# A change to a kernel

A Trainium2 kernel in raw Bass. Each change is traced through the code before it is run; then its result is given, and at the end why.

## The inputs

From the reference program:

~~~python
kernel_name = 'mk_perceiver_d2_seqx_r8_8d0760'
~~~

The reference program's inputs, by name, type and shape:

~~~text
x: float32 [32, 64, 256]
ctx_512: float32 [32, 1601, 64]
L0_xattn_Wq: float32 [256, 256]
L0_xattn_Wkv_expand: float32 [512, 64]
L0_xattn_Wout: float32 [256, 256]
L0_attn_Wq: float32 [256, 256]
L0_attn_bq: float32 [256]
L0_attn_Wk: float32 [256, 256]
L0_attn_bk: float32 [256]
L0_attn_Wv: float32 [256, 256]
L0_attn_bv: float32 [256]
L0_attn_Wo: float32 [256, 256]
L0_attn_bo: float32 [256]
L0_ffn_w1: float32 [1024, 256]
L0_ffn_w2: float32 [256, 1024]
L1_xattn_Wq: float32 [2048, 256]
L1_xattn_w_kc_q: float32 [16, 128, 192]
L1_xattn_w_kc_kv: float32 [16, 128, 64]
L1_xattn_W_qr: float32 [16, 192, 64]
L1_xattn_W_kr: float32 [16, 64, 64]
L1_xattn_Wo: float32 [256, 2048]
L1_attn_Wq: float32 [256, 256]
L1_attn_Wk: float32 [256, 256]
L1_attn_Wv: float32 [256, 256]
L1_attn_Wo: float32 [256, 256]
L1_ffn_gate_w: float32 [16, 256]
L1_ffn_sgate_w: float32 [1, 256]
L1_ffn_w13: float32 [16, 352, 256]
L1_ffn_w2: float32 [16, 256, 176]
L1_ffn_shared_gate_up_w: float32 [1408, 256]
L1_ffn_shared_down_w: float32 [256, 704]
~~~

## The kernel

This version passes the check below. Parts that the changes do not touch are left out, as marked.

~~~python
# ... lines 1 to 5 stand in the diff
F32 = mybir.dt.float32
F32R = mybir.dt.float32r
BF16 = mybir.dt.bfloat16
ALU = mybir.AluOpType
ACT = mybir.ActivationFunctionType
AX = mybir.AxisListType
P = 128
B, S, D = 32, 64, 256
NT = B * S // P
DC = D // P
H, DH = 16, 16
NP = H // 2
SLOTS = 2
ROUNDS = NT // SLOTS
EPS = 1e-5
SK = 1601
DCX = 64
FF = 1024
ROUND = 1.5 * 2.0 ** 23
LOWEST = -(2.0 - 2.0 ** -7) * 2.0 ** 127
LEAD = 2
class Steps:
    def __init__(self, engine, sem):
        self.engine, self.sem, self.base, self.n = engine, sem, 0, 0
    def start(self, base):
        self.base, self.n = base, 0
    def each(self, make):
        for g in range(SLOTS):
            last = make(g)
        self.done(last)
    def done(self, instruction):
        instruction.then_inc(self.sem, 1)
        self.n += 1
        self.engine.wait_ge(self.sem, self.base + self.n)
def rounds(engine, first, order, start=lambda r: None):
    for stage in first:
        for g in range(SLOTS):
            stage(0, g)
    with engine.Fori(0, ROUNDS - 1) as r:
        start(r)
        for stage, ahead in order:
            for g in range(SLOTS):
                stage(r + 1 if ahead else r, g)
    start(ROUNDS - 1)
    for stage, ahead in order:
        for g in range(SLOTS):
            if not ahead:
                stage(ROUNDS - 1, g)
def staggered(engine, first, body, start=lambda r: None):
    def at(r, g, ahead):
# ... lines 56 to 68 stand in the diff
                    stage(*at(r, g, ahead))
def small_attention(nc, sb, pb, sem, kind, name, w, x_all, const, nth, steps_before):
    ident, identb, maskb, head4, onesbd = (const[k] for k in ("ident", "identb", "maskb", "head4", "onesbd"))
    G = range(SLOTS)
    before = nth * NT
    stats = [sb(f"{name}_stats{g}", [P, 6]) for g in G]
    mv = [sb(f"{name}_mv{g}", [P, 3]) for g in G]
    rstd = [sb(f"{name}_rstd{g}", [P, 1]) for g in G]
    xn = [sb(f"{name}_xn{g}", [P, D]) for g in G]
    xnT = [sb(f"{name}_xnT{g}", [P, DC, P]) for g in G]
    qT = [sb(f"{name}_qT{g}", [P, DC, P]) for g in G]
    kbd = [sb(f"{name}_kbd{g}", [P, DC, 4, P]) for g in G]
    vbd = [sb(f"{name}_vbd{g}", [P, 2, NP, 2 * DH]) for g in G]
    prob = [sb(f"{name}_prob{g}", [P, H, S]) for g in G]
    rmax = [sb(f"{name}_rmax{g}", [P, H]) for g in G]
    probT = [sb(f"{name}_probT{g}", [P, NP, P]) for g in G]
    rden = [sb(f"{name}_rden{g}", [P, D]) for g in G]
    headsT = [sb(f"{name}_headsT{g}", [P, DC, P]) for g in G]
    front = [pb(f"{name}_front{g}", [P, 512]) for g in G]
    vps = [pb(f"{name}_v{g}", [P, 2, D]) for g in G]
    score = [pb(f"{name}_score{g}", [P, 2, 512]) for g in G]
    if kind == "context":
        ctxT = [sb(f"{name}_ctxT{g}", [DCX, P]) for g in G]
    if kind == "bias":
        added = sb(f"{name}_added", [P, D])
        bk4 = sb(f"{name}_bk4", [P, DC, 4])
    if kind == "rope":
        qk = [sb(f"{name}_qk{g}", [P, 2 * D]) for g in G]
        t1 = [sb(f"{name}_t1{g}", [P, 2 * D]) for g in G]
        t2 = [sb(f"{name}_t2{g}", [P, 2 * D]) for g in G]
    s_var = sem("attention_variance")
    s_rstd = sem("attention_rstd")
    s_xn = sem("attention_normalised")
    s_xT = sem("attention_x_turned")
    s_xTc = sem("attention_xT_kept")
    s_ctx = sem("attention_ctx_tile")
    s_qk = sem("attention_qk_made")
    s_v = sem("attention_v_made")
    s_qkc = sem("attention_qk_kept")
    s_vc = sem("attention_v_kept")
    s_qkT = sem("attention_qk_turned")
    s_kbd = sem("attention_k_spread")
    s_sc = sem("attention_scores")
    s_shift = sem("attention_shifted")
    s_exp = sem("attention_exp")
    s_pT = sem("attention_probs_turned")
    s_pTc = sem("attention_probT_kept")
    s_o = sem("attention_heads_made")
    s_on = sem("attention_heads_scaled")
    s_y = sem("attention_out_made")
    s_x = sem("attention_x_updated")
    s_zero = sem("attention_zeros_set")
    s_bo = sem("attention_bias_made")
    s_boc = sem("attention_bias_kept")
# ... lines 123 to 130 stand in the diff
        return r * SLOTS + before + g + 1
    def two_before(r, g):
        return LEAD + r * SLOTS + before + g - 1
    with nc.Block() as block:
        @block.gpsimd
        def _(pool):
            for g in G:
                pool.memset(vbd[g][:, :, :, :], 0.0).then_inc(s_zero, 1)
            if kind == "bias":
                pool.wait_ge(s_boc, 1)
            with pool.Fori(0, ROUNDS) as r:
                for g in G:
                    if kind == "context":
                        pool.wait_ge(s_qk, two_before(r, g))
                        pool.wait_ge(s_v, two_before(r, g))
                        pool.tensor_copy(ctxT[g][:, :], w["ctx"][:, bass.ds((r * SLOTS + g) * P, P)])\
                            .then_inc(s_ctx, 1)
                    pool.wait_ge(s_var, upto(r, g))
                    pool.tensor_tensor(rstd[g][:, :], mv[g][:, 1:2], const["minus_half"][:, 0:1], ALU.pow)\
                        .then_inc(s_rstd, 1)
                    if kind == "bias":
                        x = x_all[:, bass.ds(r * SLOTS + g, 1), :]
                        pool.wait_ge(s_xn, upto(r, g))
                        pool.tensor_tensor(x, x, added[:, :].unsqueeze(1), ALU.add).then_inc(s_xb, 1)
        @block.tensor
        def _(pe):
            if nth == 0:
                pe.sem_inc(s_qk, LEAD)
                pe.sem_inc(s_v, LEAD)
            def turn_x(r, g):
                pe.wait_ge(s_xn, upto(r, g))
                if not is_first(r):
                    pe.wait_ge(s_kbd, upto(r - 1, g))
                for c in range(DC):
# ... lines 165 to 170 stand in the diff
                        last = pe.matmul(front[g][:, :], xnT[g][:, c, :], w["qk"][:, c, :],
                                         start=(c == 0), stop=(c == DC - 1))
                elif kind == "bias":
                    for o in range(2 * DC):
                        for c in range(DC):
                            last = pe.matmul(front[g][:, o * P:(o + 1) * P], w["qk"][:, c, o * P:(o + 1) * P],
                                             xnT[g][:, c, :], start=(c == 0), stop=(c == DC - 1))
                else:
                    pe.wait_ge(s_ctx, upto(r, g))
                    for o in range(DC):
                        for c in range(DC):
                            pe.matmul(front[g][:, o * P:(o + 1) * P], w["q"][:, c, o * P:(o + 1) * P],
                                      xnT[g][:, c, :], start=(c == 0), stop=(c == DC - 1))
                    for o in range(DC):
                        last = pe.matmul(front[g][:, D + o * P:D + (o + 1) * P], w["k"][:, o * P:(o + 1) * P],
                                         ctxT[g][:, :], start=True, stop=True)
                last.then_inc(s_qk, 1)
            def project_v(r, g):
                for b in range(2):
                    if kind == "context":
                        for half in range(2):
                            o = vps[g][S * half:S * half + S, b, 0:P]
                            last = pe.matmul(o, ctxT[g][:, b * S:(b + 1) * S], w["v"][:, half, :],
                                             start=True, stop=True)
                    else:
                        for c in range(DC):
                            for half in range(2):
                                o = vps[g][S * half:S * half + S, b, 0:P]
                                last = pe.matmul(o, xnT[g][:, c, b * S:(b + 1) * S], w["v"][:, c, half, :],
                                                 start=(c == 0), stop=(c == DC - 1))
                last.then_inc(s_v, 1)
            def turn_qk(r, g):
                pe.wait_ge(s_qkc, r * SLOTS + g + 1)
                for c in range(2 * DC):
# ... lines 205 to 211 stand in the diff
                              start=True, stop=False, skip_group_check=True)
                for c in range(DC):
                    for u in range(2):
                        rows = slice(S * u, S * u + S)
                        for b in range(2):
                            last = pe.matmul(score[g][S * b:S * b + S, u, c * D:(c + 1) * D],
                                             qT[g][rows, c, b * S:(b + 1) * S], kbd[g][rows, c, :, b * S:(b + 1) * S],
                                             start=False, stop=(c == DC - 1), skip_group_check=True)
                last.then_inc(s_sc, 1)
            def turn_probs(r, g):
                pe.wait_ge(s_exp, upto(r, g))
                for j in range(NP):
                    last = pe.transpose(score[g][:, j // 4, (j % 4) * P:(j % 4 + 1) * P],
                                        prob[g][:, 2 * j:2 * j + 2, :], ident[:, :])
                last.then_inc(s_pT, 1)
            def values(r, g):
                pe.wait_ge(s_pTc, upto(r, g))
                for c in range(DC):
                    for b in range(2):
                        for i in range(4):
                            j = 4 * (i // 2) + 2 * c + i % 2
                            pe.matmul(score[g][32 * i:32 * i + 32, 0, c * P + b * S:c * P + (b + 1) * S],
                                      vbd[g][:, b, j, :], probT[g][:, j, b * S:(b + 1) * S], start=True, stop=True)
                    for i in range(4):
                        j = 4 * (i // 2) + 2 * c + i % 2
                        last = pe.matmul(score[g][32 * i:32 * i + 32, 0, D + c * P:D + (c + 1) * P],
# ... lines 238 to 246 stand in the diff
            if kind == "bias":
                for c in range(DC):
                    last = pe.matmul(front[0][:, 0:D], w["bv"][:, c:c + 1].broadcast_to([P, P]), w["o"][:, c, :],
                                     start=(c == 0), stop=(c == DC - 1))
                last.then_inc(s_bo, 1)
# ... lines 252 to 264 stand in the diff
            def keep_xT(r, g):
                act.wait_ge(s_xT, upto(r, g))
                act.copy(xnT[g][:, :, :], front[g][:, 0:D]).then_inc(s_xTc, 1)
            def keep_v(r, g):
                act.wait_ge(s_v, LEAD + upto(r, g))
                if is_first(r):
                    act.wait_ge(s_zero, SLOTS * (nth + 1))
                v = vps[g][:, :, 0:P].rearrange("p b (j d) -> p b j d", d=DH)
                act.copy(vbd[g][0:S, :, :, 0:DH], v[0:S, :, :, :])
                act.copy(vbd[g][S:P, :, :, DH:2 * DH], v[S:P, :, :, :]).then_inc(s_vc, 1)
            def keep_qk(r, g):
                if kind == "rope":
                    act.wait_ge(s_qkT, r * SLOTS + g + 1)
                else:
                    act.wait_ge(s_qk, LEAD + upto(r, g))
                if kind == "bias":
                    if is_first(r) and g == 0:
                        act.wait_ge(s_boc, 1)
                    for c in range(DC):
                        act.activation(qT[g][:, c, :], front[g][:, c * P:(c + 1) * P], ACT.Identity,
                                       bias=w["bq"][:, c:c + 1])
                    for c in range(DC):
                        for i in range(4):
                            last = act.activation(kbd[g][:, c, i, :], front[g][:, D + c * P:D + (c + 1) * P],
                                                  ACT.Identity, bias=bk4[:, c, i:i + 1], scale=head4[:, i:i + 1])
                else:
                    act.copy(qT[g][:, :, :], front[g][:, 0:D])
                    kT = front[g][:, D:2 * D].rearrange("p (c t) -> p c t", c=DC)
                    for i in range(4):
                        last = act.activation(kbd[g][:, :, i, :], kT, ACT.Identity, scale=head4[:, i:i + 1])
                last.then_inc(s_kbd, 1)
            def exps(r, g):
                act.wait_ge(s_shift, upto(r, g))
                act.activation(prob[g][:, :, :], prob[g][:, :, :], ACT.Exp, scale=DH ** -0.5).then_inc(s_exp, 1)
            def keep_probT(r, g):
                act.wait_ge(s_pT, upto(r, g))
                act.copy(probT[g][:, 0:4, :], score[g][:, 0, :])
                act.copy(probT[g][:, 4:8, :], score[g][:, 1, :]).then_inc(s_pTc, 1)
            if kind == "rope":
                staggered(act, ((keep_xT, 0), (keep_xT, 1), (keep_qk, 0), (keep_qk, 1), (keep_v, 0), (keep_v, 1),
                                (keep_xT, 2), (exps, 0)),
                          ((keep_probT, 0), (keep_xT, 3), (exps, 1), (keep_qk, 2), (keep_v, 2)))
            else:
                staggered(act, ((keep_xT, 0), (keep_xT, 1), (keep_qk, 0), (keep_v, 0), (keep_qk, 1), (keep_v, 1),
                                (exps, 0)),
                          ((keep_probT, 0), (keep_xT, 2), (exps, 1), (keep_qk, 2), (keep_v, 2)))
        @block.vector
        def _(dve):
            step = Steps(dve, s_dve)
            if nth == 0:
                dve.sem_inc(s_x, LEAD)
            if kind == "bias":
                dve.tensor_tensor(bk4[:, :, :], w["bk"][:, :].unsqueeze(2).broadcast_to([P, DC, 4]),
                                  head4[:, :].unsqueeze(1).broadcast_to([P, DC, 4]), ALU.mult)
                dve.wait_ge(s_bo, 1)
                dve.tensor_tensor(added[:, :], front[0][:, 0:D], w["bo"][:, :], ALU.add).then_inc(s_boc, 1)
            def gather(r, g):
                x = x_all[:, bass.ds(r * SLOTS + g, 1), :]
                step.done(dve.bn_stats(stats[g][:, :], x))
                dve.memset(mv[0][:, 2:3], 0.0)
                step.done(dve.bn_aggr(mv[g][:, 0:2], stats[g][:, :]))
                dve.tensor_scalar(mv[g][:, 1:2], mv[g][:, 1:2], EPS, None, ALU.add).then_inc(s_var, 1)
            def normalise(r, g):
                x = x_all[:, bass.ds(r * SLOTS + g, 1), :]
                dve.wait_ge(s_rstd, upto(r, g))
                if not is_first(r):
                    dve.wait_ge(s_xT, upto(r - 1, g))
                dve.tensor_scalar(xn[g][:, :], x, mv[g][:, 0:1], rstd[g][:, 0:1], ALU.subtract, ALU.mult)\
                    .then_inc(s_xn, 1)
            def turn(r, g):
                dve.wait_ge(s_qk, LEAD + upto(r, g))
                t2p = t2[g][:, :].rearrange("p (n e) -> p n e", e=2)
                fp = front[g][:, :].rearrange("p (n e) -> p n e", e=2)
                sn = w["sin"][:, :].rearrange("p (n e) -> p n e", e=2)
                dve.tensor_tensor(t1[g][:, :], front[g][:, :], w["cos"][:, :], ALU.mult)
                dve.tensor_tensor(t2p[:, :, 0], fp[:, :, 1], sn[:, :, 0], ALU.mult)
                step.done(dve.tensor_tensor(t2p[:, :, 1], fp[:, :, 0], sn[:, :, 1], ALU.mult))
                dve.tensor_tensor(qk[g][:, :], t1[g][:, :], t2[g][:, :], ALU.add).then_inc(s_qkc, 1)
            def shift(r, g):
                dve.wait_ge(s_sc, upto(r, g))
                sc = score[g][:, :, :].rearrange("p c (i k) -> p (c i) k", k=S)
                step.done(dve.tensor_reduce(rmax[g][:, :], sc, AX.X, ALU.max))
                dve.tensor_tensor(prob[g][:, :, :], sc, rmax[g][:, :].unsqueeze(2).broadcast_to([P, H, S]),
                                  ALU.subtract).then_inc(s_shift, 1)
            def scale_heads(r, g):
                dve.wait_ge(s_o, upto(r, g))
                step.done(dve.reciprocal(rden[g][:, :], score[g][:, 0, D:2 * D]))
                dve.tensor_tensor(headsT[g][:, :, :], score[g][:, 0, 0:D].rearrange("p (c t) -> p c t", c=DC),
                                  rden[g][:, :].rearrange("p (c t) -> p c t", c=DC), ALU.mult).then_inc(s_on, 1)
            def update_x(r, g):
# ... lines 355 to 374 stand in the diff
HALF = CQ // 2
CP = CH // 2
QW = CP * S
SKP = 1608
KQ = SKP // 4
NKT = -(-SK // P)
SKT = NKT * P
KROUNDS = 4
NSUM = NKT - 1
PIECES = 16
def context_weights(sb, prep_sb, a):
    kept = (sb("cx_wbig", [P, DC, CP, 2 * CQ]), sb("cx_mw", [P, CP, 2, 3, DCX]), sb("cx_wvo", [P, CP, D]))
    shapes = {"wq": [P, CH, D], "wkcq": [P, CH, CQ], "wqrT": [DCX, CH, 2, CQ], "wkrT": [DCX, CH, DCX],
              "wkckv": [P, CH, DCX], "woT": [P, CH, D]}
    raw = {key: prep_sb(f"cx_{key}", shape) for key, shape in shapes.items()}
    return kept, raw, [(raw[key][tuple(slice(None) for _ in shape)], a[f"cx_{key}"])
                       for key, shape in shapes.items()]
def absorb_weights(nc, sem, raw, wbig, mw, wvo):
    wq, wkcq, wqrT, wkrT, wkckv, woT = (raw[key] for key in ("wq", "wkcq", "wqrT", "wkrT", "wkckv", "woT"))
    with ExitStack() as prep:
        bank = [prep.enter_context(nc.psum_tensor(f"cx_prep{i}", [P, 512], F32)) for i in range(8)]
        s_made = sem("cx_prep_made")
        s_dve = sem("cx_prep_kept_dve")
        s_act = sem("cx_prep_kept_act")
        def big(pe, o, n):
            j, c = divmod(n, DC)
            for e in range(2):
                last = pe.matmul(o[:, e * CQ:(e + 1) * CQ], wq[:, 2 * j + e, c * P:(c + 1) * P],
                                 wkcq[:, 2 * j + e, :], start=True, stop=True)
            return last
        def rotated(pe, o, j):
            for cs in range(2):
                for e, tile, rows, cols in ((0, 0, slice(0, P), slice(0, P)), (0, 1, slice(0, 64), slice(P, CQ)),
                                            (1, 1, slice(64, P), slice(P, CQ)), (1, 2, slice(0, P), slice(0, P))):
                    at = (cs * 3 + tile) * DCX
                    last = pe.matmul(o[rows, at:at + DCX], wqrT[:, 2 * j + e, cs, cols], wkrT[:, 2 * j + e, :],
                                     start=True, stop=True)
            return last
        def values(pe, o, j):
            for e in range(2):
                last = pe.matmul(o[DCX * e:DCX * e + DCX, 0:D], wkckv[:, 2 * j + e, :], woT[:, 2 * j + e, :],
                                 start=True, stop=True)
            return last
        jobs = [(big, n, wbig[:, n % DC, n // DC, :], 2 * CQ) for n in range(CP * DC)]
        jobs += [(rotated, j, mw[:, j, :, :, :], 6 * DCX) for j in range(CP)]
        jobs += [(values, j, wvo[:, j, :], D) for j in range(CP)]
        with nc.Block() as block:
            @block.tensor
            def _(pe):
                for n, (product, j, _, _) in enumerate(jobs):
                    if n >= 8:
                        pe.wait_ge(s_act if n % 2 else s_dve, (n - 8) // 2 + 1)
                    product(pe, bank[n % 8], j).then_inc(s_made, 1)
            @block.vector
            def _(dve):
                for n, (_, _, kept, w) in enumerate(jobs):
                    if n % 2 == 0:
                        dve.wait_ge(s_made, n + 1)
                        dve.tensor_copy(kept, bank[n % 8][:, 0:w]).then_inc(s_dve, 1)
            @block.scalar
            def _(act):
                for n, (_, _, kept, w) in enumerate(jobs):
                    if n % 2 == 1:
                        act.wait_ge(s_made, n + 1)
                        act.copy(kept, bank[n % 8][:, 0:w]).then_inc(s_act, 1)
def context_attention(nc, sb, pb, sem, a, x_all, const, wbig, mw, wvo):
    ident = const["ident"]
    tab = sb("cx_tab", [P, 2, 3, S])
    kcos = sb("cx_kcos", [P, NKT, DCX])
    ksin = sb("cx_ksin", [P, NKT, DCX])
    ctx = sb("cx_ctx", [P, NKT, DCX])
    ctxr = sb("cx_ctxr", [P, NKT, DCX])
    kr = sb("cx_kr", [P, NKT, DCX])
    khl = sb("cx_khl", [P, NKT, 2, DCX])
    kp = [sb(f"cx_kp{i}", [P, SKT], F32R) for i in range(2)]
    k1 = [sb(f"cx_k1{i}", [P, SKP], F32R) for i in range(2)]
    k2 = [sb(f"cx_k2{i}", [P, SKP], F32R) for i in range(2)]
    kv = [sb(f"cx_kv{i}", [P, NKT, DCX]) for i in range(2)]
    q1 = [sb(f"cx_q1{i}", [P, 2, CP, S], F32R) for i in range(2)]
    q2 = [sb(f"cx_q2{i}", [P, 2, CP, S], F32R) for i in range(2)]
# ... lines 455 to 460 left out
    TURNS = 4
    turn = [sb(f"cx_turn{i}", [P, 2, 3, 2, S]) for i in range(TURNS)]
# ... lines 463 to 516 left out
    s_x = sem("cx_x_updated")
# ... lines 518 to 536 left out
    def batches(engine, before, batch):
        before()
        batch(0, 0, 0, True, True, True)
        with engine.Fori(0, NT - 2) as t:
            batch(2 * t + 1, t, 1, True, True, True)
            batch(2 * t + 2, t + 1, 0, True, True, True)
        batch(B - 3, NT - 2, 1, True, True, False)
        batch(B - 2, NT - 1, 0, False, True, False)
        batch(B - 1, NT - 1, 1, False, False, False)
    def is_first(n):
        return isinstance(n, int) and n == 0
    with nc.Block() as block:
        @block.sync
        def _(sp):
            def fetch(n):
                sp.dma_start(ctx[:, :, :], a["cx_ctxN"][bass.ds(n, 1), :, :, :]).then_inc(s_ctx, 16)
                sp.dma_start(ctxr[:, :, :], a["cx_ctxrN"][bass.ds(n, 1), :, :, :]).then_inc(s_ctx, 16)
            def move(n, e):
                sp.wait_ge(s_kp, KROUNDS * (n + 1))
                if not isinstance(n, int) or n >= 2:
# ... lines 557 to 559 left out
            def before():
# ... lines 561 to 573 left out
            batches(sp, before, batch)
        @block.gpsimd
        def _(pool):
# ... lines 577 to 582 left out
            def sum_keys(n):
# ... lines 584 to 586 left out
                pool.tensor_tensor(kr[:, :, :], ctx[:, :, :], ctxr[:, :, :], ALU.add).then_inc(s_kr, 1)
# ... lines 588 to 593 left out
            def add(n, kt):
# ... lines 595 to 601 left out
                pool.tensor_tensor(acc[rows, :, :], sofar, prob[slot(kt)][rows, :, :], ALU.add).then_inc(s_acc, 1)
            def before():
# ... lines 604 to 619 left out
            def batch(n, t, e, more, next, far):
                for kt in range(1, NKT):
                    add(n, kt)
# ... lines 623 to 630 left out
            batches(pool, before, batch)
        @block.tensor
        def _(pe):
# ... lines 634 to 641 left out
            def turn_x(t):
# ... lines 643 to 659 left out
            def effective(t, j):
                if is_first(t):
                    pe.wait_ge(s_rot, j + 2)
                for i in (1, 0):
                    for cs in range(2):
                        for h in range(2):
                            at = ((j + h) % 4) * P
                            for e in range(2):
                                tile = (0, 2)[e] if i == 0 else 1
                                rows = slice(0, P) if i == 0 else slice(64 * e, 64 * e + 64)
                                last = pe.matmul(mx[j // 4][DCX * e:DCX * e + DCX, 1, at:at + P],
                                                 mw[rows, j + h, cs, tile, :],
                                                 turn[(j + h) % TURNS][rows, cs, tile, :, :],
# ... lines 673 to 700 left out
            def scores(n, t, e, kt, p):
# ... lines 702 to 711 left out
            def values(n, e, kt):
# ... lines 713 to 721 left out
            def denominators(n):
                pe.wait_ge(s_acc, (n + 1) * NSUM)
                if isinstance(n, int) and n > 0:
                    pe.wait_ge(*((s_hd, n) if n % 2 else (s_x, n // 2)))
                pe.wait_ge(s_rowk, min(2 * n + 4, 2 * B) if isinstance(n, int) else 2 * n + 4)
# ... lines 727 to 735 left out
            def before():
# ... lines 737 to 740 left out
                turn_x(0)
# ... lines 742 to 753 left out
                scores(0, 0, 0, 0, 0)
                scores(0, 0, 0, 0, 1)
            def batch(n, t, e, more, next, far):
                for kt in range(NKT):
                    for third in range(3):
                        making = more and e == 0
                        if third == 2:
                            if making and 0 < kt - QUERIES_AT <= CP // 2:
                                effective(t + 1, 2 * (kt - QUERIES_AT) - 2)
                            values(n, e, kt)
                        elif kt + 1 < NKT:
                            scores(n, t, e, kt + 1, third)
                        elif next:
                            scores(n + 1, t + e, 1 - e, 0, third)
# ... lines 768 to 777 left out
                    if kt == QUERIES_AT - 1 and more and e == 0:
                        turn_x(t + 1)
# ... lines 780 to 783 left out
                    if 0 <= kt - TURN_AT < KROUNDS and more:
                        if kt == TURN_AT and not is_first(n):
                            if e == 0:
                                pe.wait_ge(s_x, t)
# ... lines 788 to 790 left out
            batches(pe, before, batch)
            denominators(B - 1)
            out(NT - 1)
        @block.scalar
        def _(act):
# ... lines 796 to 800 left out
            def keep_kv(n, e):
                act.wait_ge(s_kr, n + 1)
                if not isinstance(n, int) or n >= 2:
                    act.wait_ge(s_av, (n - 1) * NKT)
                act.copy(kv[e][:, :, :], kr[:, :, :]).then_inc(s_kv, 1)
            def keep_turned(n, t, e, r):
                act.wait_ge(s_kt, KROUNDS * n + r + 1)
                if r == 0 and (not isinstance(n, int) or n >= 2):
# ... lines 809 to 853 left out
            def before():
# ... lines 855 to 887 left out
            batches(act, before, batch)
            keep_summed(B - 1)
        @block.vector
        def _(dve):
            step = Steps(dve, s_dve)
            def gather(t, base):
                step.start(base)
                x = x_all[:, bass.ds(t, 1), :]
# ... lines 896 to 898 left out
                dve.tensor_scalar(mv[:, 1:2], mv[:, 1:2], EPS, None, ALU.add).then_inc(s_var, 1)
            def normalise(t):
                x = x_all[:, bass.ds(t, 1), :]
# ... lines 902 to 905 left out
            def rotate(t, j):
# ... lines 907 to 910 left out
                for cs in range(2):
                    last = dve.tensor_tensor(turn[j % TURNS][:, cs, :, :, :], q,
                                             tab[:, cs, :, :].unsqueeze(2).broadcast_to([P, 3, 2, S]), ALU.mult)
# ... lines 914 to 939 left out
            def scale_heads(n, e):
# ... lines 941 to 944 left out
            def update_x(t):
                dve.wait_ge(s_out, t + 1)
                x = x_all[:, bass.ds(t, 1), :]
                dve.tensor_tensor(x, misc[:, 0:D].unsqueeze(1), x, ALU.add).then_inc(s_x, 1)
            def before():
                dve.memset(ones[:, :], 1.0)
                dve.tensor_copy(identb[:, :], ident[:, :]).then_inc(s_one, 1)
                gather(0, 0)
                normalise(0)
# ... lines 954 to 958 left out
                gather(1, 2)
                normalise(1)
# ... lines 961 to 963 left out
            def batch(n, t, e, more, next, far):
                base = 6 + 6 * t - (0 if more or e else 2)
                for kt in range(NKT):
# ... lines 967 to 976 left out
                    if kt in (HEADS_AT, HEADS_AT + 1) and not is_first(n):
                        invert(n - 1, kt - HEADS_AT)
                        if kt == HEADS_AT + 1:
                            scale_heads(n - 1, 1 - e)
                    if kt == OUT_AT + 1 and e == 0 and not is_first(n):
                        update_x(t - 1)
                    if next and kt == NEGATE_AT:
                        negate_max(n + 1, base + 2 * e)
                    if kt == NORM_AT and far and e == 1:
                        gather(t + 2, base + 4)
                    if kt == NORM_AT + 2 and far and e == 1:
                        normalise(t + 2)
            batches(dve, before, batch)
            invert(B - 1, 0)
            invert(B - 1, 1)
            scale_heads(B - 1, 1)
            update_x(NT - 1)
# ... lines 994 to 1021 left out
def quantise_rows(dve, step, rows, q_out, amax, inv, back, tmp, signal):
# ... lines 1023 to 1028 left out
    step.each(lambda g: dve.tensor_scalar(tmp[g], rows[g], inv[g], ROUND, ALU.mult, ALU.add))
# ... lines 1030 to 1032 left out
def quantised_mlp(nc, sb, pb, sem, a, x_all, const, sem_later, later):
# ... lines 1034 to 1042 left out
    with ExitStack() as prep:
# ... lines 1044 to 1063 left out
        with nc.Block() as block:
            @block.vector
            def _(dve):
# ... lines 1067 to 1069 left out
                for w, q, lo, n, width in ((w1, q1, 0, FC, D), (w2, q2, FC, DC, FF)):
                    sc, rc = asum[:, lo:lo + n], rec[:, lo:lo + n]
                    step.done(dve.tensor_reduce(sc, w[:, :, :], AX.X, ALU.add, apply_absolute_value=True))
                    step.done(dve.tensor_scalar(sc, sc, 1.0 / width, 1e-5, ALU.mult, ALU.max))
                    step.done(dve.reciprocal(rc, sc))
                    step.done(dve.tensor_tensor(w[:, :, :], w[:, :, :], rc.unsqueeze(2).broadcast_to([P, n, width]),
                                                ALU.mult))
                    step.done(dve.tensor_scalar(w[:, :, :], w[:, :, :], ROUND, ROUND, ALU.add, ALU.subtract))
# ... lines 1078 to 1088 left out
            def _(pe):
# ... lines 1090 to 1127 left out
    s_x = sem("f0_x_updated")
    s_dve = sem("f0_dve_step")
    steps_ahead, dve_steps = 9, 16
    with nc.Block() as block:
        @block.gpsimd
        def _(pool):
            with pool.Fori(0, ROUNDS) as r:
# ... lines 1135 to 1139 left out
        def _(pe):
# ... lines 1141 to 1145 left out
            def up_product(r, g):
                pe.wait_ge(s_y1Tc, r * SLOTS + g + 1)
                if not (isinstance(r, int) and r == 0):
# ... lines 1149 to 1159 left out
            def down_product(r, g):
                pe.wait_ge(s_y2Tc, r * SLOTS + g + 1)
                if not (isinstance(r, int) and r == 0):
                    pe.wait_ge(s_x, r * SLOTS)
# ... lines 1164 to 1168 left out
        def _(act):
# ... lines 1170 to 1180 left out
        def _(dve):
            step = Steps(dve, s_dve)
            def normalise(r, slot):
                if slot:
                    return
                x = [x_all[:, bass.ds(r * SLOTS + g, 1), :] for g in G]
# ... lines 1187 to 1189 left out
                for g in G:
                    dve.tensor_scalar(mv[g][:, 1:2], mv[g][:, 1:2], EPS, None, ALU.add).then_inc(s_var, 1)
# ... lines 1192 to 1208 left out
            def update_x(r, g):
# ... lines 1210 to 1215 left out
                for g in G:
                    x = x_all[:, bass.ds(r * SLOTS + g, 1), :]
                    dve.tensor_tensor(x, tmp[g][:, 0:D].unsqueeze(1), x, ALU.add).then_inc(s_x, 1)
            step.start(0)
            rounds(dve, (normalise, hidden), ((normalise, 1), (quantise_hidden, 0), (hidden, 1), (update_x, 0)),
                   lambda r: step.start(r * dve_steps + steps_ahead))
E, TOPK, FE = 16, 4, 176
# ... lines 1223 to 1225 left out
def experts_weights(sb, a):
# ... lines 1227 to 1229 left out
    before = sb("moe_before", [P, E, E])
    pairs = [(wr[:, :, :], a["moe_wr"]), (before[:, :, :], a["moe_before"])]
    pairs += [(wgu[:, 4 * i:4 * i + 4], a["moe_wgu"][:, 4 * i:4 * i + 4]) for i in range(NE // 4)]
    pairs += [(wd[:, 7 * i:7 * i + 7, :], a["moe_wd"][:, 7 * i:7 * i + 7, :]) for i in range(NFC // 7)]
    return (wgu, wd, wr, before), pairs
def experts_mlp(nc, sb, pb, sem, x_all, const, wgu, wd, wr, before):
# ... lines 1236 to 1246 left out
    ahead = [sb(f"moe_ahead{g}", [P, E, E]) for g in G]
# ... lines 1248 to 1276 left out
    s_x = sem("moe_x_updated")
    s_dve = sem("moe_dve_step")
    FRONT_STEPS = 9
    def rounds(engine, tile):
        with engine.Fori(0, ROUNDS - 1) as r:
            for g in G:
                tile(r * SLOTS + g, g, True)
        for g in G:
            tile((ROUNDS - 1) * SLOTS + g, g, g + 1 < SLOTS)
    with nc.Block() as block:
        @block.gpsimd
        def _(pool):
# ... lines 1289 to 1298 left out
        def _(pe):
            pe.sem_inc(s_turn, LEAD)
            def turn_x(t, g):
# ... lines 1302 to 1311 left out
            def gate_up(t, g, e):
                if e >= RING:
                    pe.wait_ge(s_hid, LEAD + t * NE + e - RING + 1)
                else:
                    pe.wait_ge(s_hid, LEAD + t * NE)
# ... lines 1317 to 1321 left out
            def turn(t, q):
                pe.wait_ge(s_hid, LEAD + t * NE + LAST[q] + 1)
                if q >= 2:
                    pe.wait_ge(s_turnc, LEAD + t * NQ + q - 1)
                else:
                    pe.wait_ge(s_turnc, LEAD + t * NQ)
# ... lines 1328 to 1331 left out
            def down(t, q):
                pe.wait_ge(s_turnc, LEAD + t * NQ + q + 1)
                if q == 0:
                    pe.wait_ge(s_x, LEAD + t)
# ... lines 1336 to 1341 left out
            def tile(t, g, follows):
                for e in range(NE):
                    gate_up(t, g, e)
                    if e in TURN:
                        turn(t, TURN[e])
                        if TURN[e] >= 1:
                            down(t, TURN[e] - 1)
                if follows:
                    turn_x(t + 1, 1 - g)
                turn(t, NQ - 1)
# ... lines 1352 to 1355 left out
            turn_x(0, 0)
# ... lines 1357 to 1359 left out
        def _(act):
            act.sem_inc(s_turnc, LEAD)
# ... lines 1362 to 1382 left out
            def keep(t, q):
                act.wait_ge(s_turn, LEAD + t * NQ + q + 1)
# ... lines 1385 to 1394 left out
        def _(dve):
            step = Steps(dve, s_dve)
            dve.sem_inc(s_hid, LEAD)
            dve.sem_inc(s_x, LEAD)
            def normalise(t, g):
                x = x_all[:, bass.ds(t, 1), :]
# ... lines 1401 to 1403 left out
                dve.tensor_scalar(mv[g][:, 1:2], mv[g][:, 1:2], EPS, None, ALU.add).then_inc(s_var, 1)
# ... lines 1405 to 1411 left out
            def coefficients(t, g):
                dve.wait_ge(s_rx, t + 1)
                dve.tensor_scalar(rw[g][:, E:E + 1], rw[g][:, E:E + 1], 1.0, None, ALU.add)
# ... lines 1415 to 1417 left out
                other = rw[g][:, 0:E].unsqueeze(1).broadcast_to([P, E, E])
                own = rw[g][:, 0:E].unsqueeze(2).broadcast_to([P, E, E])
                step.done(dve.tensor_tensor(equal[g][:, :, :], other, own, ALU.is_equal))
                dve.tensor_tensor(ahead[g][:, :, :], other, own, ALU.is_gt)
                step.done(dve.tensor_tensor(equal[g][:, :, :], equal[g][:, :, :], before[:, :, :], ALU.mult))
                step.done(dve.tensor_tensor(ahead[g][:, :, :], ahead[g][:, :, :], equal[g][:, :, :], ALU.add))
                step.done(dve.tensor_reduce(rank[g][:, :], ahead[g][:, :, :], AX.X, ALU.add))
                dve.scalar_tensor_tensor(out=coef[g][:, 0:E], in0=rank[g][:, :], scalar=float(TOPK), in1=rw[g][:, 0:E],
                                         op0=ALU.is_lt, op1=ALU.mult).then_inc(s_cf, 1)
            def hidden(t, g, e):
                dve.wait_ge(s_silu, t * NE + e + 1)
                k = min(e, E)
                if e == 0:
                    dve.wait_ge(s_cf, t + 1)
                    dve.wait_ge(s_turn, LEAD + t * NQ)
# ... lines 1433 to 1435 left out
            def update_x(t):
                dve.wait_ge(s_acc, t + 1)
                x = x_all[:, bass.ds(t, 1), :]
                dve.tensor_tensor(x, acc[:, 0:D].unsqueeze(1), x, ALU.add).then_inc(s_x, 1)
            def tile(t, g, follows):
                for e in range(NE):
                    hidden(t, g, e)
                    if e == NE // 2 and follows:
                        step.start(t * FRONT_STEPS + FRONT_STEPS)
                        normalise(t + 1, 1 - g)
# ... lines 1446 to 1449 left out
                update_x(t)
            normalise(0, 0)
# ... lines 1452 to 1468 left out
def load(nc, sem_loaded, pairs, sem_later=None, later=()):
    with nc.Block() as block:
        @block.sync
        def _(sp):
# ... lines 1473 to 1478 left out
        def _(act):
            for dst, src in pairs[1::2]:
                act.dma_start(dst, src).then_inc(sem_loaded, 16)
def await_load(nc, sem_loaded, pairs):
    with nc.Block() as block:
        @block.sync
        def _(sp):
            sp.wait_ge(sem_loaded, 16 * len(pairs))
def attention_weights(sb, a, phase, kind):
    shapes = {"o": [P, DC, D]}
    if kind == "context":
# ... lines 1490 to 1492 left out
    if kind == "bias":
        shapes |= {"bq": [P, DC], "bk": [P, DC], "bv": [P, DC], "bo": [P, D]}
    if kind == "rope":
        shapes |= {"cos": [P, 2 * D], "sin": [P, 2 * D]}
    w = {key: sb(f"{phase}_w{key}", shape) for key, shape in shapes.items()}
    return w, [(w[key][tuple(slice(None) for _ in shape)], a[f"{phase}_{key}"]) for key, shape in shapes.items()]
def perceiver(nc, a, out):
    with ExitStack() as whole:
# ... lines 1501 to 1511 left out
        sb, _ = holder(whole)
        x_all = sb("x_all", [P, NT, D])
# ... lines 1514 to 1520 left out
        pairs = [(x_all[:, :, :], a["x"].rearrange("(t p) d -> p t d", p=P))]
# ... lines 1522 to 1524 left out
        with nc.Block() as block:
            @block.vector
            def _(dve):
# ... lines 1528 to 1530 left out
        for phase, later in GROUPS:
            with ExitStack() as later_stack, ExitStack() as prep:
# ... lines 1533 to 1540 left out
                with ExitStack() as stack:
                    sb, pb = holder(stack)
                    if phase == "f0":
                        quantised_mlp(nc, sb, pb, sem, a, x_all, const, sem_later, later_pairs)
                    else:
                        kind = {"a0": "context", "a1": "bias", "a2": "rope"}[phase]
                        w, pairs = attention_weights(sb, a, phase, kind)
                        load(nc, sem(f"s_{phase}_loaded"), pairs, sem_later, later_pairs)
                        steps = small_attention(nc, sb, pb, sem, kind, phase, w, x_all, const, nth, steps)
# ... lines 1550 to 1555 left out
                if later == "cx":
                    context_attention(nc, later_sb, later_pb, sem, a, x_all, const, *kept)
                elif later == "moe":
                    experts_mlp(nc, later_sb, later_pb, sem, x_all, const, *kept)
        s_out = sem("s_out")
        with nc.Block() as block:
            @block.sync
            def _(sp):
                sp.dma_start(out.rearrange("(t p) d -> p t d", p=P), x_all[:, :, :]).then_inc(s_out, 16)
# ... lines 1565 to 1605 left out
def kernel(**inputs):
    import concourse.bacc as bacc
    from concourse.bass_utils import run_bass_kernel_spmd
    nc = bacc.Bacc("TRN2", target_bir_lowering=False, num_devices=1)
    arrays = _layout({k: np.asarray(v) for k, v in inputs.items()})
    aps = {k: nc.dram_tensor(f"in_{k}", v.shape, mybir.dt.from_np(v.dtype), kind="ExternalInput").ap()
           for k, v in arrays.items()}
    out = nc.dram_tensor("out_x", (B * S, D), F32, kind="ExternalOutput").ap()
# ... lines 1614 to 1616 left out
~~~

## The check

Each version is built for the chip and then run in the instruction-level simulator with its race detector on. The run must end, and the outputs must be finite and agree with the reference within bounds. A version can fail by a data race, a semaphore race, a deadlock, NaN or inf, wrong values, a read of memory that it has not written, or a refusal by the build. The simulator fills memory that was never written with NaN and refuses most reads of bytes that still belong to an earlier tile.

## Change 1, to the kernel above

~~~diff
--- before.py
+++ after.py
@@ -1,5 +1,6 @@
 import math
 from contextlib import ExitStack
+from itertools import product
 import numpy as np
 import concourse.bass as bass
 from concourse import mybir
@@ -56,13 +57,14 @@
         return r + (g + ahead) // SLOTS, (g + ahead) % SLOTS
     for stage, tile in first:
         stage(*at(0, 0, tile))
-    with engine.Fori(0, ROUNDS - 2) as r:
+    peel = -(-max(ahead for _, ahead in body) // SLOTS)
+    with engine.Fori(0, ROUNDS - peel) as r:
         start(r)
         for g in range(SLOTS):
             for stage, ahead in body:
                 stage(*at(r, g, ahead))
-    start(ROUNDS - 2)
-    for r in range(ROUNDS - 2, ROUNDS):
+    start(ROUNDS - peel)
+    for r in range(ROUNDS - peel, ROUNDS):
         for g in range(SLOTS):
             for stage, ahead in body:
                 if r * SLOTS + g + ahead < NT:
@@ -123,8 +125,9 @@
     s_xb = sem("attention_bias_added")
     s_dve = sem("attention_dve_step")
     F = 3 if kind == "rope" else 2
+    qk_ahead = F
     tile_steps = 5 if kind == "rope" else 4
-    steps_ahead = 2 * (F + 1) + (F if kind == "rope" else 0) + 1
+    steps_ahead = 2 * (F + 2) + (F if kind == "rope" else 0) + 1
     def is_first(r):
         return isinstance(r, int) and r == 0
     def upto(r, g):
@@ -165,6 +168,8 @@
                     last = pe.transpose(front[g][:, c * P:(c + 1) * P], xn[g][:, c * P:(c + 1) * P], ident[:, :])
                 last.then_inc(s_xT, 1)
             def project_qk(r, g):
+                if not (isinstance(r, int) and r * SLOTS + g < qk_ahead):
+                    pe.wait_ge(s_x, LEAD + r * SLOTS + before + g + 1 - qk_ahead - 1)
                 pe.wait_ge(s_xTc, upto(r, g))
                 if kind == "rope":
                     for c in range(DC):
@@ -205,7 +210,6 @@
                     last = pe.transpose(front[g][:, c * P:(c + 1) * P], qk[g][:, c * P:(c + 1) * P], ident[:, :])
                 last.then_inc(s_qkT, 1)
             def scores(r, g):
-                pe.wait_ge(s_x, two_before(r, g))
                 pe.wait_ge(s_kbd, upto(r, g))
                 for u in range(2):
                     pe.matmul(score[g][:, u, :], identb[:, :], maskb[:, :].unsqueeze(1).broadcast_to([P, 8, S]),
@@ -238,9 +242,11 @@
                                          onesbd[:, :], probT[g][:, j, :], start=True, stop=True)
                 last.then_inc(s_o, 1)
             def out(r, g):
+                last_tile = isinstance(r, int) and r * SLOTS + g == NT - 1
                 pe.wait_ge(s_on, upto(r, g))
+                pe.wait_ge(s_vc, upto(r, g) if last_tile else upto(r, g) + 1)
                 for c in range(DC):
-                    last = pe.matmul(score[g][:, 1, 0:D], headsT[g][:, c, :], w["o"][:, c, :],
+                    last = pe.matmul(vps[1 - g][:, :, P:D], headsT[g][:, c, :], w["o"][:, c, :],
                                      start=(c == 0), stop=(c == DC - 1))
                 last.then_inc(s_y, 1)
             pe.wait_ge(s_zero, SLOTS * (nth + 1))
@@ -252,13 +258,14 @@
                 pe.wait_ge(s_boc, 1)
             if kind == "rope":
                 staggered(pe, ((turn_x, 0), (turn_x, 1), (project_qk, 0), (project_qk, 1), (turn_qk, 0), (turn_qk, 1),
-                               (project_v, 0), (project_v, 1), (turn_x, 2), (project_qk, 2), (scores, 0)),
-                          ((turn_probs, 0), (turn_x, 3), (scores, 1), (values, 0), (turn_qk, 2), (project_qk, 3),
-                           (project_v, 2), (out, 0)))
+                               (project_v, 0), (project_v, 1), (turn_x, 2), (project_qk, 2), (scores, 0), (turn_probs, 0),
+                               (turn_x, 3)),
+                          ((scores, 1), (values, 0), (turn_qk, 2), (project_qk, 3), (project_v, 2), (turn_probs, 1),
+                           (turn_x, 4), (out, 0)))
             else:
                 staggered(pe, ((turn_x, 0), (turn_x, 1), (project_qk, 0), (project_v, 0), (project_qk, 1),
-                               (project_v, 1), (scores, 0)),
-                          ((turn_probs, 0), (turn_x, 2), (scores, 1), (values, 0), (project_qk, 2), (project_v, 2),
+                               (project_v, 1), (scores, 0), (turn_probs, 0), (turn_x, 2)),
+                          ((scores, 1), (values, 0), (project_qk, 2), (project_v, 2), (turn_probs, 1), (turn_x, 3),
                            (out, 0)))
         @block.scalar
         def _(act):
@@ -355,20 +362,20 @@
                 dve.wait_ge(s_y, upto(r, g))
                 if kind == "bias":
                     dve.wait_ge(s_xb, r * SLOTS + g + 1)
-                x = x_all[:, bass.ds(r * SLOTS + g, 1), :]
-                dve.tensor_tensor(x, score[g][:, 1, 0:D].unsqueeze(1), x, ALU.add).then_inc(s_x, 1)
+                x = x_all[:, bass.ds(r * SLOTS + g, 1), :].rearrange("p a (b d) -> p (a b) d", b=2)
+                dve.tensor_tensor(x, vps[1 - g][:, :, P:D], x, ALU.add).then_inc(s_x, 1)
             def start(r):
                 step.start(r * SLOTS * tile_steps + steps_before + steps_ahead)
             step.start(steps_before)
             if kind == "rope":
                 staggered(dve, ((gather, 0), (gather, 1), (normalise, 0), (normalise, 1), (gather, 2), (normalise, 2),
-                                (turn, 0), (turn, 1), (turn, 2), (gather, 3), (normalise, 3), (shift, 0)),
-                          ((gather, 4), (shift, 1), (normalise, 4), (scale_heads, 0), (turn, 3), (update_x, 0)),
+                                (turn, 0), (turn, 1), (turn, 2), (gather, 3), (normalise, 3), (shift, 0), (gather, 4)),
+                          ((shift, 1), (normalise, 4), (scale_heads, 0), (turn, 3), (gather, 5), (update_x, 0)),
                           start)
             else:
                 staggered(dve, ((gather, 0), (gather, 1), (normalise, 0), (normalise, 1), (gather, 2), (normalise, 2),
-                                (shift, 0)),
-                          ((gather, 3), (shift, 1), (normalise, 3), (scale_heads, 0), (update_x, 0)),
+                                (shift, 0), (gather, 3)),
+                          ((shift, 1), (normalise, 3), (scale_heads, 0), (gather, 4), (update_x, 0)),
                           start)
     return steps_before + NT * tile_steps
 CH, CK, CQ = 16, 128, 192
~~~

### Trace

1. Hunks in order.
   - Import: adds `product`.
   - `staggered`: the loop ends at `ROUNDS - peel`, and the tail starts there.
   - Constants: `qk_ahead = F`; `steps_ahead` uses F + 2.
   - `project_qk`: gains a wait on `s_x`.
   - `scores`: loses its wait on `s_x`.
   - `out`: gains a wait on `s_vc` and writes `vps[1 - g][:, :, P:D]` instead of `score[g][:, 1, 0:D]`.
   - PE orders: `turn_probs` runs one tile ahead, and `turn_x` one tile further ahead.
   - `update_x`: reads `vps[1 - g]` with a rearranged x.
   - DVE orders: `gather` runs one tile further ahead.

2. Import. `absorb_weights` binds `product` as its own loop variable, so the module name is only shadowed there. This is harmless.

3. Peel, with NT = 16 and ROUNDS = 8.
   - Context/bias: PE max ahead 3 gives peel 2; ACT 2 gives 1; DVE 4 gives 2.
   - Rope: PE 4 gives 2; ACT 3 gives 2; DVE 5 gives 3.
   - The last looped tile plus ahead is 2(8 - peel) - 1 + ahead. ACT in context/bias: 13 + 2 = 15. DVE in rope: 9 + 5 = 14. PE in rope: 11 + 4 = 15.
   - None exceeds 15, and the tail guards with `< NT`. Each tile is done once: the first list holds tiles 0 to ahead - 1 for every stage (rope `gather` 0–4, `turn_x` 0–3; otherwise `gather` 0–3, `turn_x` 0–2).

4. Do the DVE step counts match?
   - Rope first list: five gathers × 2, three turns and one shift make 14. The formula gives 2·5 + 3 + 1 = 14.
   - Otherwise: 4 × 2 + 1 = 9, and the formula gives 2·4 + 1 = 9.
   - Per trip, rope has shift 1, scale 1, turn 1, gather 2 = 5; the others have 4. Both equal `tile_steps`. The tail calls `start` once and keeps counting.

5. The new home of `out`: `vps[g]` is [P, 2, 256] fp32, which is 2 KiB, one bank. v occupies columns 0:P of each half and `out` occupies P:D. Tile t writes the bank of tile t+1's v. Could ACT be reading that bank?
   - `pe.wait_ge(s_vc, ... upto(r, g) + 1)` requires keep_v(t+1), whose second copy increments. The ACT queue is FIFO, so the first copy is covered too.
   - For t = 0 the wait is `before + 2`, met by the first list's keep_v 0 and 1. For t = 14 it needs keep_v(15), issued in ACT's trip 13. Tile 15 is `last_tile`, waits for 16 + before and writes `vps[0]`, whose last v was tile 14. No loop reaches tile 15, so the integer test sees it.

6. Can project_v(t+3), the next user of `vps[1 - g]`, overwrite or collide with update_x(t)?
   - Context/bias: PE's trip t+1 runs project_qk(t+3) first. Its wait is LEAD + before + (t+3) - 2 = LEAD + before + t + 1, meaning updates 0..t are done. For t = 0, tile 3 waits for one update.
   - Rope: trip t+1 runs project_qk(t+4), whose wait is LEAD + before + t + 1, before project_v(t+3). That is the same bound.
   - keep_v(t+3) follows project_v(t+3), so the ACT read cannot meet the DVE read. Skipped waits (tiles 0, 1, and 2 in rope) have no earlier `out` in the bank.

7. Does `start=True` in `out` destroy another group? The Trainium skill's PSUM page says first_mm clears written-bits over the whole bank and written quadrants, without erasing data. Project_v(t+1) stopped earlier on PE and was kept; no group is open. The c = 1 matmul follows c = 0 directly and accumulates. A later project_v start clears bits only after update_x has read.

8. Operand legality. The output has 2 × 128 columns, the moving operand 256, inside one bank; flat and split shapes already meet in `scores`. The DVE add takes one PSUM input and one SBUF input. Rearranging [P, 1, 256] with a = 1 gives [P, 2, 128], matching element order: b selects columns 128b.

9. The removed wait in `scores`. Scores(t+1) overwrites both `score[1 - g]` banks, last used by tile t-1.
   - Bank 1 no longer holds `out`. Its probT read precedes values(t-1), which waited on `s_pTc`.
   - Bank 0 is read by scale_heads(t-1). PE ends trip t-1 with out(t-1), waiting on `s_on` for that tile, whose increment is on the last reader. Scores(t+1) follows on the same queue, so the ordering remains.

10. Early `turn_probs`. In trip t it writes `score[1 - g]` for t+1 after `s_exp(t+1)`, which follows shift's read. Scale_heads(t) reads the other slot's banks. keep_probT(t+1) overwrites `probT[1 - g]` only after turn_probs(t+1), hence after values(t-1). shift(t+2) writes prob after scores(t+2), which follows turn_probs(t).

11. Early `turn_x`.
   - Context/bias: turn_x(t+3) writes `front[1 - g]` after `s_kbd(t+1)`; rope turn_x(t+4) writes `front[g]` after `s_kbd(t+2)`, itself after turn_qk(t+2).
   - The resulting keep_xT overwrites xnT only after project_v of two tiles earlier: project_v(t+1) and project_v(t+2) respectively, both already issued.
   - `normalise` still waits for the earlier transpose before reusing xn.

12. Early `gather`. Rope gather(t+5) reuses mv of slot 1 - g; normalise(t+3) ran in the previous trip after `s_rstd`, so Pool had read it. Context/bias gather(t+4) follows normalise(t+2). Pool writes rstd only after the new `s_var`, and update_x touches only tile t of x.

13. Do the new waits form a cycle?
   - Rope trip t: project_qk(t+3) needs update_x(t-1), which depends on out(t-1) in the prior PE trip, and keep_xT(t+3), whose turn_x was also in the prior trip. turn_probs(t+1) needs exps(t+1), after scores(t+1). turn_x(t+4) needs keep_qk(t+2), which ACT reaches after exps(t+1), with turn_qk(t+2) issued earlier, and normalise(t+4), before scale_heads(t) on DVE. out(t) then needs scale_heads(t).
   - Context: Pool's rstd(t+3) first needs project_v(t+1), in PE's prior trip.
   - Bias: Pool's xb follows normalise of the same tile. turn(t+3) needs project_qk(t+3), already issued before out(t).
   - First lists: rope turn_x 3 needs keep_qk 1 and normalise 3, both earlier in their lists; the others' turn_x 2 needs keep_qk 0 and normalise 2. turn_probs 0 needs exps 0, after shift 0. No cycle appears.

14. Semaphores. `s_x` still has only DVE increments, and `s_vc` only ACT's; both are cumulative across phases through `before`. project_qk(2) asks only for LEAD + before outside rope.

15. Forecast: the riskiest access is project_v rewriting a bank that update_x may be reading. It is closed by `pe.wait_ge(s_x, LEAD + r * SLOTS + before + g + 1 - qk_ahead - 1)`, with `s_vc` closing the other direction. No fault was found; the residual risk is in the builder's handling of the rearranged dynamic slice.

Verdict before the run: it passes the check (chance of passing: 88 in 100).

### Result

The version failed with a data race.

~~~text
PsumBankConflict: PSUM bank conflict (core 0): PE WRITE(a2_v1) and the earlier DVE READ(a2_v1) both use PSUM bank 3, partitions 0-31, and nothing orders them: the earlier instruction is DVE instruction #2093 and engine PE is only synchronized with DVE instructions through #2092.
Prior Instruction I-7433 : DVE TensorTensor wait:S[attention_out_made]>=45 out=[dt.float32@x_all_set+3072:[[4096, 128], [1, 256]]] in=[dt.float32@a2_v1_set+128:[[512, 128], [256, 2], [1, 128]], dt.float32@x_all_set+3072:[[4096, 128], [1, 256]]] op=AluOpType.add  update:S[attention_x_updated]++1
Current Instruction I-6933 :  PE Matmult out=[dt.float32@a2_v1_set:[[512, 64], [1, 128]]] in=[dt.float32@a2_wv_set:[[512, 128], [1, 128]], dt.float32@a2_xnT1_set:[[256, 128], [1, 64]]] start_tensor_calc=True stop_tensor_calc=False tile_size=(128, 64) tile_position=(0, 0) 
~~~

## Trying a fix

The DVE read is `update_x` in phase a2 (rope): `x_all_set+3072` is tile 12, and 32 + 12 + 1 gives its wait of 45. It reads `vps[1]`. The PE write, with `a2_xnT1`, is `project_v(15)` in trip 13. Step 6 relies on `project_qk(t+4)` to wait for update t, but for t = 12 that is tile 16, which the tail omits. `project_qk(15)` asks for updates only through 11. `turn_qk(15)` waits on `turn(15)`, issued just before `update_x(12)`: hence #2092 against #2093. Moving `out` into `vps` with its guard in `project_qk` set this off. A repair must order every `project_v(n)` after update n - 3, so the wait belongs in `project_v`. Outside rope, `project_qk` of the same tile already waits. `out(15)` follows update 13 through `s_on`.

~~~diff
--- before.py
+++ after.py
@@ -192,4 +192,6 @@
                 last.then_inc(s_qk, 1)
             def project_v(r, g):
+                if not is_first(r):
+                    pe.wait_ge(s_x, two_before(r, g) - 1)
                 for b in range(2):
                     if kind == "context":
~~~

For tile n the wait asks for LEAD + before + n - 2, so updates 0 to n - 3 are done; tile 15 now waits for update 12. That update needs `out(12)`, `turn(15)` and `shift(13)`, whose PE producers are all issued in trip 12, so no cycle arises. In the loop the bound equals one already waited for, and tile 2 asks only for the starting count. The remaining risk is a fault later in the rope tail that the stop hid. Chance of passing: 90 in 100.

The patched version passed the check.

The run confirms the cause and the cure: with the wait in `project_v`, tile 15 keeps its guard in the tail, and the check passes; the patched version was not run on a chip. In the loop the new wait repeats a bound already waited for, so it adds no order there. In rope the older wait in `project_qk` is now stricter than its own write to `front` needs.

## Why change 1 failed

The rule comes from the message and the Trainium skill's PSUM page: a PE write and a VectorE read on one bank and quadrant collide even at disjoint columns, as the v and `out` halves of `vps` are. Overlapping on a chip (not run), they raise an error and can return wrong data. Before the change `out` wrote `score`, and `scores`, which overwrites it, held the `s_x` wait itself, so no tail could drop one without the other.

The trace in hindsight. Step 6 went wrong: "Rope: trip t+1 runs project_qk(t+4), whose wait is LEAD + before + t + 1, before project_v(t+3). That is the same bound." It assumed that the guarding stage exists in every trip. It was traced for the steady loop and not for the last tiles.

Step 3 had noted that the tail guards with `< NT`, but used it only to show that no tile runs twice or past 15; it did not ask which waits vanish with the dropped stages. The printed orders show it: in rope the wait sits at ahead 3 and the write at ahead 2, while outside rope both sit at 2, so step 6's context and bias result stands.

Step 15 then named the right access and called it closed by the very wait that is missing before tile 15's `project_v`. Step 7's "A later project_v start clears bits only after update_x has read." rests on the same bound and fails for that tile in rope; the patched version makes it hold. Step 6's conclusion on `keep_v(t+3)` holds even there, by another path: ACT runs `keep_v(15)` after `exps(14)`, which waits for `shift(14)`, and the DVE issues that after `update_x(12)`.

To carry over. When a software-pipelined stage relies on a wait inside another stage with a larger look-ahead, run the peeled tail by hand: the stage that waits is dropped one or more tiles before the stage it protects.
